# A change to a kernel

A Trainium2 kernel in raw Bass. Each change is traced through the code before it is run; then its result is given, and at the end why.

## The inputs

The reference program's inputs, by name, type and shape:

~~~text
L0_attn_x: float32 [2, 1024, 128]
L0_attn_Wq: float32 [128, 128]
L0_attn_bq: float32 [128]
L0_attn_Wk: float32 [128, 128]
L0_attn_bk: float32 [128]
L0_attn_Wv: float32 [128, 128]
L0_attn_bv: float32 [128]
L0_attn_Wo: float32 [128, 128]
L0_attn_bo: float32 [128]
L0_attn_attn_scale: float32 [1]
L0_ffn_gate_weight: float32 [32, 128]
L0_ffn_e_score_correction_bias: float32 [32]
L0_ffn_experts_gate_up: float32 [32, 128, 128]
L0_ffn_experts_down: float32 [32, 128, 64]
L0_ffn_shared_gate_w: float32 [128, 128]
L0_ffn_shared_up_w: float32 [128, 128]
L0_ffn_shared_down_w: float32 [128, 128]
~~~

## The kernel

This version passes the check below. Parts that the changes do not touch are left out, as marked.

~~~python
import concourse.bass as bass
from concourse import mybir
from concourse.alu_op_type import AluOpType as ALU
from contextlib import ExitStack
P = 128
B, T, C = 2, 1024, 128
HEADS, D = 16, 8
CHUNK = 64
E, I, TOP_K = 32, 64, 6
N_GROUP, TOPK_GROUP = 8, 4
ROUTE_SCALE = 2.5
EPS = 1e-5
BANK = 512
NTOK = B * T
NT = NTOK // P
NC = NTOK // BANK
KT = T // P
HG = 4
GPB = HEADS // HG
NG = B * GPB
STRIP = P // HG
NS = 3
NPAIR = E // 2
WIDE_G = N_GROUP + 8 - TOPK_GROUP
WIDE_E = E + 8 - TOP_K
NU = NPAIR + 1
ROWS_QK = 48
HALF_ROWS = 64
K_EXP = ROWS_QK + 3
PER_HALF = HG // 2
ONES = float.fromhex("0x1.007f000000000p+0")
PART_QT = ((3, 2, 1, 0), (6, 5, 4))
PART_KEYS = HG * KT // 2
def max_cells(part):
    units, last = [], KT - 1
    for qt in PART_QT[part]:
        n = T - P * qt
        first, second = min(n, BANK), n - min(n, BANK)
        for k0, m in ((P * qt, first), (P * qt + BANK, second)):
            if m == 2 * P:
                units.append([(j, qt, k0, m, j * m, k0 == P * qt) for j in range(2)])
            elif m > P:
                units += [[(j, qt, k0, m, 0, k0 == P * qt)] for j in range(2)]
    if part == 0:
        units.append([(j, q, P * last if q == last else P * q + BANK, P, b * 2 * P + j * P, q == last)
                      for b, q in enumerate((last, 3)) for j in range(2)])
    return units
def max_entries():
    entries, waiting = [], []
    for g in range(NG):
        for part in range(2):
            units = [("unit", g, part, cells, half_) for cells in max_cells(part) for half_ in range(2)]
            entries += units[0:TOP_AFTER] + waiting + units[TOP_AFTER:]
            waiting = [("top", g, part, None, None)]
    return entries + waiting
TOP_AFTER = 4
MAX_RING = 3
ENTRIES = max_entries()
NM = sum(2 * len(max_cells(part)) for part in range(2))
READS_THROUGH, TOPS_THROUGH = ([sum(e[0] == kind for e in ENTRIES[:k + 1]) for k in range(len(ENTRIES))]
                               for kind in ("unit", "top"))
FIRST_OF = {e[1]: k for k, e in reversed(list(enumerate(ENTRIES))) if e[0] == "unit"}
TOP_ENTRY = {(e[1], e[2]): k for k, e in enumerate(ENTRIES) if e[0] == "top"}
PART_STARTS = {next(k for k, e in enumerate(ENTRIES) if e[:3] == ("unit", g, part)) for g in range(NG) for part in range(2)}
LAST_OF = {(e[1], e[2]): k for k, e in enumerate(ENTRIES) if e[0] == "unit"}
def blocks():
    lower = [kt for pair in zip(range(KT - 1, KT // 2 - 1, -1), range(KT // 2 - 1, -1, -1)) for kt in pair]
    return [(kt, 0) for kt in lower] + [(kt, 1) for kt in range(KT - 1, KT // 2 - 1, -1)]
BLOCKS = blocks()
NB = len(BLOCKS)
LOWER = KT
QCOLS = [P * (kt + 1) - BANK if h else min(BANK, P * (kt + 1)) for kt, h in BLOCKS]
DIAGONAL = [kt // (KT // 2) == h for kt, h in BLOCKS]
NDIAG = sum(DIAGONAL)
DIAG_BEFORE = [sum(DIAGONAL[:c]) for c in range(NB)]
SLOTS = 4
def exp_units():
    return [(c, js) for c, m in enumerate(QCOLS) for js in (((0, 1),) if 2 * m <= BANK else ((0,), (1,)))]
EXPU = exp_units()
NE = len(EXPU)
EXPS_UP_TO = [sum(u[0] <= c for u in EXPU) for c in range(NB)]
PROJ_BANK = 6
RAW_SLOTS = 6
QUAD = 4
CB = 4
TAIL = ([("out", 0, t) for t in range(QUAD)] + [("turn", 0, 0), ("proj", 0, 0)]
        + [("out", 1, t) for t in range(QUAD)] + [("turn", 1, 0), ("x1T", 0, 0), ("proj", 1, 0), ("logit", 0, 0),
                                                  ("x1T", 1, 0), ("logit", 1, 0), ("comb", 0, 0), ("comb", 1, 0)])
FIRST_TAIL = ([("out", 0, t) for t in range(QUAD)] + [("turn", 0, 0), ("proj", 0, 0)]
              + [("out", 1, t) for t in range(QUAD)] + [("turn", 1, 0), ("x1T", 0, 0), ("logit", 0, 0), ("proj", 1, 0),
                                                        ("comb", 0, 0), ("x1T", 1, 0), ("logit", 1, 0), ("comb", 1, 0)])
TAILS = (FIRST_TAIL, TAIL)
TAIL_AT = dict(zip([*range(1, 15), 19, 21, 31, 32], range(len(TAIL))))
NORM_AT = (8, 15)
ROUTER_AT, ROUTER_SLICES = 22, 8
LAST = -3e38
POOL_RANK = {"first": 0, "split": 1, "values": 2, "unit": 3, "mask": 4}
BETWEEN_MASKS = [c for c in range(LOWER) if DIAGONAL[c]][:3]
def attention_order():
# ... lines 100 to 102 left out
    hop, rows_latency, load = 240, 6500, 7500
    LEAD = 1.5
# ... lines 105 to 149 left out
    def ready_e():
        k = i["e"]
        g, n = ev[k]
        c = EXPU[n][0]
        out = max(top_done.get((g, BLOCKS[c][1]), 1e18) + rows_latency, x_done.get(ev[k - 2], 1e18) if k >= 2 else 0)
        last = NB * g + c - SLOTS
        if last >= 0:
            out = max(out, v_done.get((last // NB, last % NB), 1e18) - 300)
        return out
    def ready_m():
        k = i["m"]
        kind, g, part, _, _ = ENTRIES[k]
        if k / (NM + 2) - i["e"] / NE > LEAD and i["e"] < len(ev):
            return 1e18
        out = m_done.get(k - MAX_RING, 0)
        if kind == "top":
            out = max(out, joined.get(g, 1e18) if part == 0 else m_done[LAST_OF[g, part]] + hop)
        if g >= NS:
            out = max(out, e_done.get((g - NS, NE - 1), 1e18) + load)
        return out
    def ready_v():
        g, c = vv[i["v"]]
        out = x_done.get((g, EXPS_UP_TO[c] - 1), 1e18)
        if DIAGONAL[c]:
            out = max(out, masked.get((g, c), 1e18))
        if c == 0:
            out = max(out, copied.get((g - 1, 1), 1e18))
        elif c == LOWER:
            out = max(out, copied.get((g, 0), 1e18))
        return out
    def ready_t():
        return tail_ready if i["m"] == len(mm) else 1e18
    while any(i[k] < len(s) for k, s in streams.items()):
        run_act(t)
        run_pool(t)
        ready = [(f(), rank, k) for rank, (k, f, s) in enumerate(
            (("t", ready_t, tt), ("m", ready_m, mm), ("e", ready_e, ev), ("v", ready_v, vv))) if i[k] < len(s)]
        now = [c for c in ready if c[0] <= t]
        others = [max(a[3], act) for a in act_todo] + [max(a[3], pool) for a in pool_todo]
        if not now and others and min(c[0] for c in ready) > min(others):
            run_act(min(others))
            run_pool(min(others))
            continue
        when, _, k = min(now, key=lambda c: c[1]) if now else min(ready)
        t = max(t, when)
        if k == "e":
            g, n = ev[i[k]]
            c, js = EXPU[n]
            cols = len(js) * QCOLS[c]
            t += cols / 2.4 + 150
            e_done[g, n] = t
            act_todo.append(("x", g, n, t + hop, 2 * cols / 1.2 + 150))
        elif k == "m":
            n = i[k]
            kind, g, part, cells, _ = ENTRIES[n]
            if kind == "unit":
                cols = sum(cell[3] for cell in cells)
                t += cols / 3.9 + 100 * sum(cell[5] for cell in cells)
                dve = max(dve, t + hop) + cols / 0.96 + 130
                m_done[n] = dve
                if n - 1 == LAST_OF[g, 0]:
                    dve += 150
                    joined[g] = dve + hop
            else:
                t += P / 2.4 + 60
                m_done[n] = t + hop + 600
                act_todo.append(("n", g, part, t + hop, 350))
            tail_ready = dve
        elif k == "t":
            kind, q, _ = FIRST_TAIL[i[k]]
            if kind == "x1T":
                masks_before.append(sum(x_done.get((g, EXPS_UP_TO[c] - 1), 1e18) <= t - 1500
                                        for g in range(NG) for c in range(NB) if DIAGONAL[c]))
            t += {"proj": 900, "logit": 400, "comb": 250}.get(kind, 250)
            tail_ready = t + lag[kind]
            if kind == "proj" and q == 0:
                x1_ready = t + 6200
            elif kind == "logit":
                routed = t + 9000
            elif kind == "comb":
                x1_ready = routed + 5500
            what, q, _ = FIRST_TAIL[i[k] + 1] if i[k] + 1 < len(FIRST_TAIL) else ("", 0, 0)
            if what == "x1T":
                tail_ready = max(tail_ready, x1_ready)
            elif what == "comb":
                tail_ready = max(tail_ready, routed)
            if kind in ("turn", "x1T", "logit", "comb"):
                act_todo.append(("t", 0, i[k], t + hop, 500))
        else:
            g, c = vv[i[k]]
            t += 4 * QCOLS[c] / 2.4 + 80
            v_done[g, c] = t
            if c == LOWER - 1:
                act_todo.append(("c", g, 0, t + hop, 590))
            elif c == NB - 1:
                act_todo.append(("c", g, 1, t + hop, 590))
        pe_order.append((k, *streams[k][i[k]]))
        i[k] += 1
    run_act(1e18)
    run_pool(1e18)
    return pe_order, act_order, pool_order, masks_before, t
def build(nc, a, out):
    f32, bf16, f32r = mybir.dt.float32, mybir.dt.bfloat16, mybir.dt.float32r
    ACT, AX = mybir.ActivationFunctionType, mybir.AxisListType
    ctx = ExitStack()
    with ctx:
        def sb(name, shape, dt):
            return ctx.enter_context(nc.sbuf_tensor(name, shape, dt))
        def sem(name):
            return ctx.enter_context(nc.semaphore(name))
        ident = sb("ident", [P, P], f32)
        ident_of = [sb(f"ident_of_{n}", [P, P], bf16) for n in range(2)]
        mask_of = [sb(f"mask_of_{n}", [P, P], bf16) for n in range(2)]
        wo = sb("wo", [P, C], f32)
        bq, bk, bqs = (sb(n, [P, 1], f32) for n in ("bq", "bk", "bqs"))
        scale = sb("scale", [P, 1], f32)
        bob, ebias = sb("bob", [P, C], f32), sb("ebias", [P, E], f32)
        gate_w = sb("gate_w", [P, E], f32)
        gate_hi, gate_lo = sb("gate_hi", [P, E], f32r), sb("gate_lo", [P, E], f32r)
        w_raw = sb("w_raw", [P, RAW_SLOTS, 2 * P], f32)
        w_hi, w_lo = (sb(n, [P, NU, 2 * P], f32r) for n in ("w_hi", "w_lo"))
        w_down = sb("w_down", [P, NU, P], f32)
        x = sb("x", [P, NT, C], f32)
        Vg = sb("Vg", [P, 2, KT, HG, STRIP], f32)
        rows_q = sb("rows_q", [P, NS, PER_HALF * T], bf16)
        rows_k = sb("rows_k", [P, NS, PER_HALF * T], bf16)
        comb_rows = sb("comb_rows", [P, CB, BANK], f32)
        combT = sb("combT", [E, NTOK], f32)
        mx = sb("mx", [P, 4 * PART_KEYS], f32)
        mh = sb("mh", [PART_KEYS, 2, 3, P], bf16)
        mr = sb("mr", [PART_KEYS, 2, P], f32)
        mn = sb("mn", [PART_KEYS, 2, P], f32)
        oT = sb("oT", [P, NG, T], f32)
        rec = sb("rec", [P, 2, HEADS], f32)
        stats = sb("stats", [P, NT, 6], f32)
        mv = sb("mv", [P, NT, 2], f32)
        ve, half, rstd = (sb(n, [P, NT], f32) for n in ("ve", "half", "rstd"))
        csum, cs2 = sb("csum", [P, KT], f32), sb("cs2", [P, KT], f32)
        with ExitStack() as early:
            def first(name, shape, dt):
                return early.enter_context(nc.sbuf_tensor(name, shape, dt))
            xT, V = first("xT", [P, NTOK], f32), first("V", [P, NT, C], f32)
            wq, wk, wv, bvr = (first(n, [P, C], f32) for n in ("wq", "wk", "wv", "bvr"))
            first("filler", [P, 4 * C], f32)
            probs = first("probs", [P, SLOTS, HG, BANK], f32)
        x1hi, x1lo = (sb(n, [P, NTOK], f32r) for n in ("x1hi", "x1lo"))
        att, attT = (sb(n, [P, QUAD * C], f32) for n in ("att", "attT"))
        sg, au, hh, moT = (sb(n, [P, 2, BANK], f32) for n in ("sg", "au", "hh", "moT"))
        yy = sb("yy", [P, 2, QUAD, C], f32)
        q32 = oT[:, 0, :].rearrange("p (s n) -> p s n", s=2)
        r32 = oT[:, 1, :].rearrange("p (s n) -> p s n", s=2)
        parts = oT[:, 2:8, :].rearrange("p a b -> p (a b)").bitcast(bf16).rearrange("p (s h n) -> p s h n", h=3,
                                                                                    n=BANK)
        work = oT[:, 0:GPB, :].rearrange("p a b -> p (a b)")
        at = [0]
        def piece_of(n):
            at[0] += n
            return work[:, at[0] - n:at[0]]
        sc, sfc, comb, ex = (piece_of(KT * E) for _ in range(4))
        comb3 = comb.rearrange("p (t e) -> p t e", e=E)
# ... lines 310 to 313 left out
        ps = ctx.enter_context(nc.psum_tensor("ps", [P, 8 * BANK], f32))
        def bank(n, cols=BANK, at=0):
            return ps[:, n * BANK + at:n * BANK + at + cols]
        wq_loaded = sem("wq_loaded")
        proj_loaded = sem("proj_loaded")
        xT_loaded = [sem(f"xT_loaded_{n}") for n in range(NC)]
        wv_loaded = sem("wv_loaded")
        mask_consts_loaded = sem("mask_consts_loaded")
        v_consts_loaded = sem("v_consts_loaded")
        tail_consts_loaded = sem("tail_consts_loaded")
        comb_stored = [sem(f"comb_stored_{n}") for n in range(NC)]
        comb_rows_loaded = [sem(f"comb_rows_loaded_{n}") for n in range(CB)]
        unit_loaded = [sem(f"unit_loaded_{n}") for n in range(RAW_SLOTS)]
        bq_scaled = sem("bq_scaled")
        proj_done = sem("proj_done")
        proj_copied = sem("proj_copied")
        split_steps = sem("split_steps")
        parts_ready = sem("parts_ready")
        parts_stored = [sem("parts_stored_0"), sem("parts_stored_1")]
        v_projected = sem("v_projected")
        v_ready = sem("v_ready")
        slot0_cleared = sem("slot0_cleared")
        slots_cleared = sem("slots_cleared")
        rows_loaded = [sem(f"rows_loaded_{n}") for n in range(NS)]
        max_rows_loaded = [[sem(f"max_rows_loaded_{part}_{n}") for n in range(NS)] for part in range(2)]
        max_scores = sem("max_scores")
        tops_ready = sem("tops_ready")
        max_read = sem("max_read")
        max_joined = sem("max_joined")
        max_stored = sem("max_stored")
        tops_copied = sem("tops_copied")
        max_split_steps = sem("max_split_steps")
        max_split = sem("max_split")
        exp_scores = sem("exp_scores")
        exps_ready = sem("exps_ready")
        values_ready = sem("values_ready")
        values_used = sem("values_used")
        output_copied = [sem("output_copied_0"), sem("output_copied_1")]
        unit_split_steps = sem("unit_split_steps")
        out_by_token = sem("out_by_token")
        sums_inverted = sem("sums_inverted")
        out_by_channel = sem("out_by_channel")
        projected = sem("projected")
        x_biased = sem("x_biased")
        consts_set = sem("consts_set")
        stats_ready = sem("stats_ready")
        moments_ready = sem("moments_ready")
        var_ready = sem("var_ready")
        rstd_ready = sem("rstd_ready")
        x1_normed = sem("x1_normed")
        x1_by_channel = sem("x1_by_channel")
        x1_high = sem("x1_high")
        gate_split = sem("gate_split")
# ... lines 367 to 385 left out
        def pairs(i):
            return i - (i + NU - 1) // NU
        def wait_read(eng, i):
            if i % NU:
                eng.wait_ge(gated_ready, pairs(i + 1))
            else:
                eng.wait_ge(hidden_ready, i + 1)
        MAX_BANK = 5
        VALUES = 4
        def max_bank(k):
            return MAX_BANK + k % MAX_RING
        def maxima_of(plane):
            of = mx[:, plane * PART_KEYS:(plane + 1) * PART_KEYS]
            return of, of.rearrange("p (j q) -> p j q", q=KT // 2)
        def wait_max_bank(pe, k):
            if ENTRIES[k][0] == "unit":
                pe.wait_ge(max_read, READS_THROUGH[k])
            else:
                pe.wait_ge(tops_copied, TOPS_THROUGH[k])
        ACC, BACK = 6, 7
        BACK_AT = {34: 0, 39: 1, 55: 2}
        SUM_AT = {at + 2: n for at, n in BACK_AT.items()}
        STORE_AT = {at + 9: n for at, n in SUM_AT.items() if n < NC - 2}
        ROOT_AT = {NORM_AT[0] + 1: (2, 2 * QUAD), NORM_AT[1] + 1: (3, 3 * QUAD),
                   **{at + 2: (4 + n, QUAD * n) for at, n in SUM_AT.items()}, NC * NU: (7, 3 * QUAD)}
        def tail_bank(b, k):
            which = k % 2 if b == 0 else 1
            return tail_read[which], bank(6 + which)
        def tail_count(b, k):
            return k // 2 + 1 if b == 0 else len(FIRST_TAIL) // 2 + k + 1
        def wait_step(eng, b, k):
            eng.wait_ge(tail_bank(b, k)[0], tail_count(b, k))
        def load_row_tensor(eng, g, which):
            b, r = g // GPB, slice((g % GPB) * STRIP, (g % GPB + 1) * STRIP)
            s, dst = g % NS, (rows_q, rows_k)[which]
            for half_ in range(2):
# ... lines 422 to 429 left out
                for row, n, src in spans:
                    eng.dma_start(dst[at + row:at + row + n, s, :], src).then_inc(rows_loaded[s], 16)
        ROWS_ALL = 12 * 16
        MAX_ROWS_ALL = 2 * 16
        pe_order, act_order, pool_order, masks_before, _ = attention_order()
        block = ctx.enter_context(nc.Block())
        @block.sync
        def _(sp):
            def load_chunk(n):
                sp.dma_start(xT[:, n * BANK:(n + 1) * BANK],
                             a["xT"][:, n * BANK:(n + 1) * BANK]).then_inc(xT_loaded[n], 16)
            load_chunk(0)
            sp.dma_start(wq[:, :], a["wqT"]).then_inc(wq_loaded, 16)
# ... lines 443 to 449 left out
            for of, name in ((ident_of, "ident_bf16"), (mask_of, "mask_qk")):
                for n in range(2):
                    src = a[name][n * HALF_ROWS:(n + 1) * HALF_ROWS, :].unsqueeze(0)
                    sp.dma_start(of[n][:, :], src.to_broadcast([2, HALF_ROWS, P])).then_inc(mask_consts_loaded, 16)
            sp.dma_start(bvr[:, :], a["bv"].to_broadcast([P, C])).then_inc(v_consts_loaded, 16)
            sp.dma_start(ident[:, :], a["ident"]).then_inc(v_consts_loaded, 16)
            def load_rows(g):
                if g == GPB:
                    sp.wait_ge(parts_stored[1], 16 * NC)
                load_row_tensor(sp, g, 0)
                load_row_tensor(sp, g, 1)
            def store_parts(n):
                q_or_k, n4 = n % 2, n // 2
                sp.wait_ge(parts_ready, n + 1)
                half_batch = slice((n4 % 2) * BANK, (n4 % 2 + 1) * BANK)
                sp.dma_start(scr[q_or_k, n4 // 2][:, :, half_batch].rearrange("h c t -> c h t"),
                             parts[:, n, :, :]).then_inc(parts_stored[n4 // 2], 16)
# ... lines 467 to 481 left out
            def load_unit(u):
                if u >= RAW_SLOTS:
                    sp.wait_ge(unit_split_steps, 2 * (u - RAW_SLOTS + 1))
                sp.dma_start(w_raw[:, u % RAW_SLOTS, :],
                             a["unitT"][:, u, 0:2 * P]).then_inc(unit_loaded[u % RAW_SLOTS], 16)
# ... lines 487 to 499 left out
            def store_output(n):
                sp.wait_ge(y_ready, QUAD * (n + 1))
                sp.dma_start(out[n * BANK:(n + 1) * BANK, :].rearrange("(t p) c -> p t c", p=P),
                             yy[:, n % 2, :, :]).then_inc(out_stored[n % 2], 16)
# ... lines 504 to 517 left out
                        u += 1
            sp.wait_ge(exp_scores, NE * (NG - 2))
            for n in range(NC):
                sp.wait_ge(comb_stored[n], 16)
                for u in range(NPAIR):
                    p, i = NPAIR * n + u, NU * n + 1 + u
                    if i in STORE_AT:
                        store_output(STORE_AT[i])
                    if p >= CB:
                        q = p - CB
                        sp.wait_ge(hidden_ready, q + q // NPAIR + 2)
                    for e in range(2):
                        sp.dma_start(comb_rows[e * I:(e + 1) * I, p % CB, :],
                                     a["weights"][2 * u + e:2 * u + e + 1, n * BANK:(n + 1) * BANK]
                                     .to_broadcast([I, BANK])).then_inc(comb_rows_loaded[p % CB], 16)
            store_output(NC - 2)
            store_output(NC - 1)
            for s in range(2):
                sp.wait_ge(out_stored[s], 16 * NC // 2)
        @block.gpsimd
        def _(pool):
            for s in range(1, NS):
                for at in (HALF_ROWS // 2, 3 * HALF_ROWS // 2):
                    pool.memset(rows_k[at:at + HALF_ROWS // 2, s, :].bitcast(f32), ONES).then_inc(slots_cleared, 1)
            pool.wait_ge(slots_cleared, 2 * (NS - 1))
            pool.memset(half[:, :], -0.5).then_inc(consts_set, 1)
            pool.memset(Vg[:, :, :, :, :], 0.0).then_inc(consts_set, 1)
            pool.wait_ge(consts_set, 2)
            pool.memset(Vg[:, :, :, :, D:D + 1], 1.0).then_inc(consts_set, 1)
            pool.wait_ge(consts_set, 3)
            def values(g):
                pool.wait_ge(v_consts_loaded, 16 * 2)
                pool.wait_ge(v_ready, 2 * (g // GPB + 1))
                if g >= 2:
                    pool.wait_ge(values_used, NB * (g - 1))
                c0 = (g % GPB) * STRIP
                src = V[:, (g // GPB) * KT:(g // GPB + 1) * KT, c0:c0 + STRIP]
                bias = bvr[:, c0:c0 + STRIP].rearrange("p (j d) -> p j d", d=D)
                pool.tensor_tensor(Vg[:, g % 2, :, :, 0:D], src.rearrange("p k (j d) -> p k j d", d=D),
                                   bias.unsqueeze(1).to_broadcast([P, KT, HG, D]), ALU.add).then_inc(values_ready, 1)
                pool.wait_ge(values_ready, g + 1)
            def mask(g, c):
                pool.wait_ge(exps_ready, NE * g + EXPS_UP_TO[c])
                at = QCOLS[c] - P
                v = probs[:, c % SLOTS, :, :]
                first_chunk = v[0:CHUNK, :, at:at + P].rearrange("p j (c t) -> p j c t", c=2)
                second_chunk = v[CHUNK:P, :, at + CHUNK:at + P]
                pool.affine_select(out=first_chunk, in_=first_chunk, compare_op=ALU.is_ge, fill=0.0, base=0,
                                   pattern=[[0, HG], [-2 * P, 2], [1, CHUNK]], channel_multiplier=-1).then_inc(squares_masked, 1)
                n = 2 * (NDIAG * g + DIAG_BEFORE[c])
                pool.wait_ge(squares_masked, n + 1)
                pool.affine_select(out=second_chunk, in_=second_chunk, compare_op=ALU.is_ge, fill=0.0, base=0,
                                   pattern=[[0, HG], [1, CHUNK]], channel_multiplier=-1).then_inc(squares_masked, 1)
                pool.wait_ge(squares_masked, n + 2)
            def split_unit(u):
                pool.wait_ge(unit_loaded[u % RAW_SLOTS], 16 * (u // RAW_SLOTS + 1))
                pool.tensor_copy(w_hi[:, u, :], w_raw[:, u % RAW_SLOTS, :]).then_inc(unit_split_steps, 1)
                pool.wait_ge(unit_split_steps, 2 * u + 1)
                pool.tensor_tensor(w_lo[:, u, :], w_raw[:, u % RAW_SLOTS, :], w_hi[:, u, :],
                                   ALU.subtract).then_inc(unit_split_steps, 1)
                pool.wait_ge(unit_split_steps, 2 * u + 2)
            def root(n, at, k):
                pool.wait_ge(var_ready, n + 1)
                pool.tensor_tensor(rstd[:, at:at + k], ve[:, at:at + k], half[:, at:at + k],
                                   ALU.pow).then_inc(rstd_ready, 1)
                pool.wait_ge(rstd_ready, n + 1)
# ... lines 584 to 596 left out
            def begin():
                values(0)
                pool.wait_ge(tail_consts_loaded, 16 * 5)
                pool.tensor_tensor(x[:, :, :], x[:, :, :], bob[:, :].unsqueeze(1).to_broadcast([P, NT, C]),
                                   ALU.add).then_inc(x_biased, 1)
                pool.wait_ge(x_biased, 1)
                values(1)
# ... lines 604 to 622 left out
        def _(act):
# ... lines 624 to 626 left out
            for n in range(2 * NC):
# ... lines 628 to 630 left out
                how = dict(scale=scale[:, 0:1], bias=bqs[:, 0:1]) if n % 2 == 0 else dict(bias=bk[:, 0:1])
                act.activation(q32[:, n % 2, :], bank(PROJ_BANK + n % 2), ACT.Identity, **how).then_inc(proj_copied, 1)
                act.activation(parts[:, n, 0, :], bank(PROJ_BANK + n % 2), ACT.Identity, **how).then_inc(proj_copied, 1)
            act.wait_ge(parts_stored[0], 16 * NC)
            act.wait_ge(slot0_cleared, 2)
            load_row_tensor(act, 0, 1)
            for n in range(NC):
                act.wait_ge(v_projected, n + 1)
                act.copy(V[:, 4 * n:4 * n + 4, :], bank(n).rearrange("p (t c) -> p t c", c=C)).then_inc(v_ready, 1)
            def exponentials(g, n):
                c, js = EXPU[n]
# ... lines 642 to 649 left out
                else:
                    src, dst = src[:, :, 0:cols], dst[:, :, js[0], :]
                act.activation(dst, src, ACT.Exp).then_inc(exps_ready, 1)
            def copy_top(g, part):
                k = TOP_ENTRY[g, part]
                if g >= 1:
                    act.wait_ge(max_split, 2 * g + part - 1)
                act.wait_ge(tops_ready, 2 * g + part + 1)
                act.activation(mn[:, part, :], bank(max_bank(k), P)[0:PART_KEYS, :], ACT.Copy,
                               scale=-1.0).then_inc(tops_copied, 1)
            def copy_output(g, h):
                act.wait_ge(values_used, NB * g + (NB if h else LOWER))
                act.copy(oT[:, g, h * BANK:(h + 1) * BANK], bank(VALUES)).then_inc(output_copied[h], 1)
            def tail_step(b, k):
                kind, q, _ = TAILS[b][k]
                n, (o, src) = 2 * b + q, tail_bank(b, k)
                if kind == "turn":
                    act.wait_ge(out_by_channel, n + 1)
                    act.copy(attT[:, :], src).then_inc(o, 1)
                elif kind == "x1T":
                    act.wait_ge(x1_by_channel, n + 1)
                    if n == 0:
                        act.wait_ge(values_ready, NG)
                    act.copy(x1hi[:, n * BANK:(n + 1) * BANK], src).then_inc(x1_high, 1)
                elif kind == "logit":
                    act.wait_ge(logits_ready, n + 1)
# ... lines 676 to 678 left out
                    if b == 0:
                        act.activation((first, second)[q], src[:, 0:QUAD * E], ACT.Exp, scale=-1.0).then_inc(o, 1)
                    elif q == 0:
                        act.copy(first, src[:, 0:QUAD * E]).then_inc(o, 1)
                    else:
                        act.activation(second, src[:, 0:QUAD * E], ACT.Exp, scale=-1.0).then_inc(o, 1)
                        k0 = TAIL.index(("logit", 0, 0))
                        act.wait_ge(tail_bank(b, k0)[0], tail_count(b, k0))
                        act.activation(first, first, ACT.Exp, scale=-1.0).then_inc(first_exps, 1)
                elif kind == "comb":
                    act.wait_ge(comb_by_expert, n + 1)
                    cols = slice(n * BANK, (n + 1) * BANK)
                    act.copy(combT[:, cols], src[0:E, :]).then_inc(o, 1)
                    act.wait_ge(o, tail_count(b, k))
                    act.dma_start(a["weights"][:, cols], combT[:, cols]).then_inc(comb_stored[n], 16)
# ... lines 694 to 702 left out
            def expert_sum(n):
                act.wait_ge(down_done, NU * (n + 1))
                if n >= 2:
                    act.wait_ge(sum_by_token, n - 1)
                act.copy(moT[:, n % 2, :], bank(ACC)).then_inc(sum_copied, 1)
            for i in range(NC * NU + 1):
                if i >= NU and i % NU == 2:
                    expert_sum(i // NU - 1)
                if i - 1 in TAIL_AT:
                    tail_step(1, TAIL_AT[i - 1])
                if i < NC * NU:
                    act.wait_ge(gates_ready, i + 1)
                    if i >= 2:
                        wait_read(act, i - 2)
                    act.activation(sg[:, i % 2, :], bank(i % 2), ACT.Silu).then_inc(silu_ready, 1)
            expert_sum(NC - 1)
        @block.vector
        def _(dve):
            for at in (HALF_ROWS // 2, 3 * HALF_ROWS // 2):
                dve.memset(rows_k[at:at + HALF_ROWS // 2, 0, :].bitcast(f32), ONES).then_inc(slot0_cleared, 1)
            for n in range(2 * NC):
                s = n % 2
                dve.wait_ge(proj_copied, 2 * n + 2)
                dve.tensor_tensor(r32[:, s, :], q32[:, s, :], parts[:, n, 0, :], ALU.subtract).then_inc(split_steps, 1)
                dve.wait_ge(split_steps, 2 * n + 1)
                dve.tensor_copy(parts[:, n, 1, :], r32[:, s, :]).then_inc(split_steps, 1)
                dve.wait_ge(split_steps, 2 * n + 2)
                dve.tensor_tensor(parts[:, n, 2, :], r32[:, s, :], parts[:, n, 1, :],
                                  ALU.subtract).then_inc(parts_ready, 1)
            def reduce(k):
                _, g, part, cells, half_ = ENTRIES[k]
                (j, qt, _, m, _, first), per = cells[0], len(cells)
                j += half_ * PER_HALF
                if g >= 1 and k in PART_STARTS:
                    dve.wait_ge(tops_ready, TOPS_THROUGH[k] if part else 2 * g - 1)
                dve.wait_ge(max_scores, READS_THROUGH[k])
                src = bank(max_bank(k), per * m).rearrange("p (j m) -> p j m", j=per)
                if per == 4:
                    at = PART_KEYS + KT // 2 * j + qt % (KT // 2)
                    src = src.rearrange("p (b j) m -> p b j m", b=2)
                    dst = mx[:, at:at + 2 * PART_KEYS].rearrange("p (b n) -> p b n", b=2)[:, :, 0:KT:KT // 2]
                else:
                    dst = maxima_of(part if first else 2)[1][:, j:j + per, qt % (KT // 2)]
                dve.tensor_reduce(dst, src, AX.X, ALU.max).then_inc(max_read, 1)
                if part == 1 and k == LAST_OF[g, 0] + 1:
                    dve.wait_ge(max_read, READS_THROUGH[k - 1])
                    dve.tensor_tensor(maxima_of(0)[0], maxima_of(0)[0], maxima_of(2)[0],
                                      ALU.max).then_inc(max_joined, 1)
            for k in range(len(ENTRIES)):
                if ENTRIES[k][0] == "unit":
                    reduce(k)
            dve.wait_ge(tail_consts_loaded, 16 * 5)
            dve.tensor_copy(gate_hi[:, :], gate_w[:, :]).then_inc(gate_split, 1)
            dve.wait_ge(gate_split, 1)
            dve.tensor_tensor(gate_lo[:, :], gate_w[:, :], gate_hi[:, :], ALU.subtract).then_inc(gate_split, 1)
            dve.wait_ge(x_biased, 1)
            steps = [0]
            def steps_before(n):
                steps[0] += n
                return steps[0] - n
            def output(b, k):
                _, q, i = TAILS[b][k]
                t, (done, src) = KT * b + QUAD * q + i, tail_bank(b, k)
                o = src.rearrange("p (h e) -> p h e", e=STRIP)
                dve.wait_ge(out_by_token, t + 1)
                dve.reciprocal(rec[:, t % 2, :], o[:, :, D]).then_inc(sums_inverted, 1)
                dve.wait_ge(sums_inverted, t + 1)
                if i == 0 and t:
                    dve.wait_ge(out_by_channel, 2 * b + q)
                if t == 0:
# ... lines 773 to 776 left out
            def residual(b, k):
                n, (done, src) = 2 * b + TAILS[b][k][1], tail_bank(b, k)
                dve.wait_ge(projected, n + 1)
                quad = x[:, QUAD * n:QUAD * (n + 1), :]
                dve.tensor_tensor(quad, src.rearrange("p (t c) -> p t c", c=C), quad, ALU.add).then_inc(done, 1)
            def statistics(b, k):
                n, (done, _) = 2 * b + TAILS[b][k][1], tail_bank(b, k)
                dve.wait_ge(done, tail_count(b, k))
                for t in range(QUAD * n, QUAD * (n + 1)):
                    dve.bn_stats(stats[:, t, :], x[:, t, :]).then_inc(stats_ready, 1)
            def aggregate(n, before):
                dve.wait_ge(stats_ready, before + QUAD)
                for t in range(QUAD * n, QUAD * (n + 1)):
                    dve.bn_aggr(mv[:, t, :], stats[:, t, :]).then_inc(moments_ready, 1)
                dve.wait_ge(moments_ready, before + QUAD)
                quad = slice(QUAD * n, QUAD * (n + 1))
                dve.tensor_scalar(ve[:, quad], mv[:, quad, 1], EPS, None, ALU.add).then_inc(var_ready, 1)
            def first_norm(n, before):
                dve.wait_ge(rstd_ready, before + 1)
                for t in range(QUAD * n, QUAD * (n + 1)):
                    dve.tensor_scalar(x[:, t, :], x[:, t, :], mv[:, t, 0:1], rstd[:, t:t + 1],
                                      ALU.subtract, ALU.mult).then_inc(x1_normed, 1)
            def x1_low(b, k):
                n, (done, src) = 2 * b + TAILS[b][k][1], tail_bank(b, k)
                dve.wait_ge(x1_high, n + 1)
                cols = slice(n * BANK, (n + 1) * BANK)
                dve.tensor_tensor(x1lo[:, cols], src, x1hi[:, cols], ALU.subtract).then_inc(done, 1)
            sc3, sfc3 = (v.rearrange("p (t e) -> p t e", e=E) for v in (sc, sfc))
            per = E // N_GROUP
            def router(b, n, lo, hi):
                tiles, flat = slice(lo, hi), slice(lo * E, hi * E)
                per_tile = hi - lo
                if n == 0:
# ... lines 810 to 813 left out
                    if b == 0:
                        dve.memset(gs[:, tiles, N_GROUP:], LAST).then_inc(router_steps, 1)
                        dve.memset(msk[:, tiles, E:], LAST).then_inc(router_steps, 1)
                        dve.wait_ge(router_steps, steps_before(2) + 2)
                    dve.tensor_scalar(ex[:, flat], ex[:, flat], 1.0, None, ALU.add).then_inc(router_steps, 1)
                    dve.wait_ge(router_steps, steps_before(1) + 1)
                    dve.reciprocal(sc[:, flat], ex[:, flat]).then_inc(router_steps, 1)
                    steps_before(1)
                elif n == 1:
                    dve.wait_ge(router_steps, steps_before(1))
                    dve.tensor_tensor(sfc3[:, tiles, :], sc3[:, tiles, :],
                                      ebias[:, :].unsqueeze(1).to_broadcast([P, per_tile, E]),
                                      ALU.add).then_inc(router_steps, 1)
                    dve.wait_ge(router_steps, steps_before(1))
                    dve.tensor_reduce(gs[:, tiles, 0:N_GROUP], sfc[:, flat].rearrange("p (t g e) -> p t g e", e=per, g=N_GROUP),
                                      AX.X, ALU.max).then_inc(router_steps, 1)
                elif n == 2:
                    dve.wait_ge(router_steps, steps_before(per_tile))
                    for t in range(lo, hi):
                        dve.max(g8[:, t, :], gs[:, t, 0:N_GROUP]).then_inc(router_steps, 1)
                elif n == 3:
                    dve.wait_ge(router_steps, steps_before(1))
                    dve.memset(g8[:, tiles, TOPK_GROUP:], LAST).then_inc(router_steps, 1)
                    dve.wait_ge(router_steps, steps_before(per_tile))
                    for t in range(lo, hi):
                        dve.match_replace(g_rest[:, t, :], g8[:, t, :], gs[:, t, :], LAST).then_inc(router_steps, 1)
                    dve.wait_ge(router_steps, steps_before(1))
                    dve.tensor_tensor(keep[:, tiles, :], gs[:, tiles, 0:N_GROUP], g_rest[:, tiles, 0:N_GROUP],
# ... lines 842 to 847 left out
                elif n == 4:
                    dve.wait_ge(router_steps, steps_before(per_tile))
                    for t in range(lo, hi):
                        dve.max(m8[:, t, :], msk[:, t, 0:E]).then_inc(router_steps, 1)
                elif n == 5:
                    dve.wait_ge(router_steps, steps_before(1))
                    dve.memset(m8[:, tiles, TOP_K:], LAST).then_inc(router_steps, 1)
                    dve.wait_ge(router_steps, steps_before(per_tile))
                    for t in range(lo, hi):
                        dve.match_replace(rest[:, t, :], m8[:, t, :], msk[:, t, :], LAST).then_inc(router_steps, 1)
                elif n == 6:
                    dve.wait_ge(router_steps, steps_before(1))
# ... lines 860 to 864 left out
                elif n == 7:
                    dve.wait_ge(router_steps, steps_before(1))
                    dve.tensor_reduce(csum[:, tiles], comb3[:, tiles, :], AX.X, ALU.add).then_inc(router_steps, 1)
                    dve.wait_ge(router_steps, steps_before(1))
                    dve.tensor_scalar(csum[:, tiles], csum[:, tiles], 1e-20, None, ALU.add).then_inc(router_steps, 1)
                    dve.wait_ge(router_steps, steps_before(1))
                    dve.reciprocal(cs2[:, tiles], csum[:, tiles]).then_inc(router_steps, 1)
# ... lines 872 to 909 left out
            def second_sum(n):
                dve.wait_ge(sum_by_token, n + 1)
                if n >= 2:
                    dve.wait_ge(out_stored[n % 2], 16 * (n // 2))
                dve.tensor_tensor(yy[:, n % 2, :, :], bank(BACK).rearrange("p (t c) -> p t c", c=C),
                                  x[:, QUAD * n:QUAD * (n + 1), :], ALU.add).then_inc(y_summed, 1)
            def second_norm(n, step):
                if step == 0:
# ... lines 918 to 955 left out
        def _(pe):
            def project_values(t):
                n = t // QUAD
                mm = pe.matmul(bank(n, P, t % QUAD * P), xT[:, t * P:(t + 1) * P], wv[:, :], start=True, stop=True)
                if t % QUAD == QUAD - 1:
                    mm.then_inc(v_projected, 1)
            pe.wait_ge(wq_loaded, 16)
            for n in range(2 * NC):
# ... lines 964 to 969 left out
                n4 = n // 2
                pe.matmul(bank(PROJ_BANK + n % 2), (wq, wk)[n % 2][:, :], xT[:, n4 * BANK:(n4 + 1) * BANK],
                          start=True, stop=True).then_inc(proj_done, 1)
                if n == 1:
                    pe.wait_ge(wv_loaded, 16)
# ... lines 975 to 978 left out
            project_values(NT - 1)
            def max_entry(k):
                kind, g, part, cells, half_ = ENTRIES[k]
                s = g % NS
                if k >= MAX_RING:
                    wait_max_bank(pe, k - MAX_RING)
                if kind == "top":
                    if g == 0:
                        pe.wait_ge(v_consts_loaded, 16 * 2)
                    if part == 0:
                        pe.wait_ge(max_joined, g + 1)
                    else:
                        pe.wait_ge(max_read, READS_THROUGH[LAST_OF[g, part]])
                    pe.transpose(bank(max_bank(k), P)[0:PART_KEYS, :], maxima_of(part)[0],
                                 ident[:, :]).then_inc(tops_ready, 1)
                    return
                if k == FIRST_OF[g]:
                    pe.wait_ge(rows_loaded[s], ROWS_ALL * (g // NS + 1))
                    if g == 0:
                        pe.wait_ge(mask_consts_loaded, 16 * 4)
                        pe.wait_ge(proj_copied, 4 * NC)
                r0 = half_ * HALF_ROWS
                for j, qt, k0, m, at, first in cells:
                    q = rows_q[r0:r0 + ROWS_QK, s, j * T + qt * P:j * T + (qt + 1) * P]
                    mm = pe.matmul(bank(max_bank(k), m, at), q,
                                   rows_k[r0:r0 + ROWS_QK, s, j * T + k0:j * T + k0 + m],
                                   start=True, stop=not first, tile_position=(r0, 0))
                    for piece, cols in ((0, CHUNK), (1, P)) if first else ():
                        mm = pe.matmul(bank(max_bank(k), cols, at), ident_of[piece][r0:r0 + HALF_ROWS, :],
                                       mask_of[piece][r0:r0 + HALF_ROWS, 0:cols], start=False, stop=piece == 1,
                                       tile_position=(r0, 0))
                mm.then_inc(max_scores, 1)
            def exp_unit(g, n):
                s = g % NS
                c, js = EXPU[n]
                (kt, upper), cols = BLOCKS[c], QCOLS[c]
                if n == 0 or c == LOWER and n == EXPS_UP_TO[c - 1]:
                    pe.wait_ge(max_rows_loaded[upper][s], MAX_ROWS_ALL * (g // NS + 1))
                if g == 0 and n < 2:
                    pe.wait_ge(v_ready, 2 * n + 2)
                if NE * g + n >= 2:
                    pe.wait_ge(exps_ready, NE * g + n - 1)
                for a_, j in enumerate(js):
                    for half_ in range(2):
                        r = slice(half_ * HALF_ROWS, half_ * HALF_ROWS + K_EXP)
                        q0 = j * T + upper * BANK
                        mm = pe.matmul(bank((n % 2) * 2 + half_, cols, a_ * cols),
                                       rows_k[r, s, j * T + kt * P:j * T + (kt + 1) * P],
                                       rows_q[r, s, q0:q0 + cols],
                                       start=True, stop=True, tile_position=(half_ * HALF_ROWS, 0))
                mm.then_inc(exp_scores, 1)
            def values(g, c):
# ... lines 1031 to 1040 left out
                for j in range(HG):
                    mm = pe.matmul(bank(VALUES, cols)[STRIP * j:STRIP * (j + 1), :],
                                   Vg[:, g % 2, kt, j, :], probs[:, c % SLOTS, j, 0:cols],
                                   start=c in (0, LOWER), stop=c in (LOWER - 1, NB - 1),
                                   tile_position=(0, STRIP * j), skip_group_check=True)
                mm.then_inc(values_used, 1)
            def tail_step(b, k):
                kind, q, i = TAILS[b][k]
                n, (done, dst) = 2 * b + q, tail_bank(b, k)
                if b == 0 and k < 2:
                    pe.wait_ge(max_read, NM * NG)
                    pe.wait_ge(tops_copied, 2 * NG)
                else:
# ... lines 1054 to 1096 left out
            def up(i):
                n, u = i // NU, i % NU
                cols = slice(n * BANK, (n + 1) * BANK)
                for half_, dst, ready in ((0, bank(i % 2), gates_ready), (1, bank(2 + i % 2), ups_ready)):
                    if i >= 2 and half_ == 0:
                        pe.wait_ge(silu_ready, i - 1)
                    if i >= 2 and half_ == 1:
                        wait_read(pe, i - 2)
                    w = slice(half_ * P, (half_ + 1) * P)
                    pe.matmul(dst, w_hi[:, u, w], x1hi[:, cols], start=True, stop=False)
                    pe.matmul(dst, w_hi[:, u, w], x1lo[:, cols], start=False, stop=False)
                    pe.matmul(dst, w_lo[:, u, w], x1hi[:, cols], start=False, stop=True).then_inc(ready, 1)
            for kind, g, n in pe_order:
                if kind == "e":
# ... lines 1111 to 1123 left out
            def down(i):
                n, u = i // NU, i % NU
                if i == 0:
                    pe.wait_ge(downs_loaded, 16)
                pe.wait_ge(hidden_ready, i + 1)
                if u == 0 and n >= 1:
                    pe.wait_ge(sum_copied, n)
                pe.matmul(bank(ACC), w_down[:, u, :], hh[:, i % 2, :], start=u == 0,
                          stop=u == NU - 1).then_inc(down_done, 1)
            def back(n):
                pe.wait_ge(sum_copied, n + 1)
                if n == 0:
                    wait_step(pe, 1, TAIL.index(("comb", 1, 0)))
                else:
                    pe.wait_ge(y_summed, n)
                for t in range(QUAD):
                    mm = pe.transpose(bank(BACK, P, t * P), moT[:, n % 2, t * P:(t + 1) * P], ident[:, :])
                mm.then_inc(sum_by_token, 1)
# ... lines 1142 to 1153 left out
def kernel(**inputs):
# ... lines 1155 to 1160 left out
    def by_depth(w):
        return w.reshape(GPB, HG, D, -1).transpose(0, 2, 1, 3).reshape(C, -1)
# ... lines 1163 to 1166 left out
    at = np.arange(P)
# ... lines 1168 to 1185 left out
    for name, array in arrays.items():
        array = np.ascontiguousarray(array)
        feeds[f"in_{name}"] = array
        a[name] = nc.dram_tensor(f"in_{name}", array.shape, mb.dt.from_np(array.dtype), kind="ExternalInput").ap()
    a["scratch"] = nc.dram_tensor("scratch", (2, B, 3, C, T), mb.dt.bfloat16).ap()
    a["weights"] = nc.dram_tensor("weights", (E, NTOK), mb.dt.float32).ap()
    out = nc.dram_tensor("out", (NTOK, C), mb.dt.float32, kind="ExternalOutput").ap()
# ... lines 1193 to 1196 left out
~~~

## The check

Each version is built for the chip and then run in the instruction-level simulator with its race detector on. The run must end, and the outputs must be finite and agree with the reference within bounds. A version can fail by a data race, a semaphore race, a deadlock, NaN or inf, wrong values, a read of memory that it has not written, or a refusal by the build. The simulator fills memory that was never written with NaN and refuses most reads of bytes that still belong to an earlier tile.

## Change 1, to the kernel above

~~~diff
--- before.py
+++ after.py
@@ -45,6 +45,9 @@
         units.append([(j, q, P * last if q == last else P * q + BANK, P, b * 2 * P + j * P, q == last)
                       for b, q in enumerate((last, 3)) for j in range(2)])
     return units
+def masked_by_sum(cell):
+    _, _, _, m, _, first = cell
+    return first and m > 2 * P
 def max_entries():
     entries, waiting = [], []
     for g in range(NG):
@@ -204,8 +207,8 @@
             kind, g, part, cells, _ = ENTRIES[n]
             if kind == "unit":
                 cols = sum(cell[3] for cell in cells)
-                t += cols / 3.9 + 100 * sum(cell[5] for cell in cells)
-                dve = max(dve, t + hop) + cols / 0.96 + 130
+                t += cols / 3.9 + 100 * sum(cell[5] and not masked_by_sum(cell) for cell in cells)
+                dve = max(dve, t + hop) + cols / 0.96 + 130 + 40 * masked_by_sum(cells[0])
                 m_done[n] = dve
                 if n - 1 == LAST_OF[g, 0]:
                     dve += 150
@@ -260,6 +263,7 @@
         ident = sb("ident", [P, P], f32)
         ident_of = [sb(f"ident_of_{n}", [P, P], bf16) for n in range(2)]
         mask_of = [sb(f"mask_of_{n}", [P, P], bf16) for n in range(2)]
+        mask_row, summed = sb("mask_row", [P, BANK], f32), sb("summed", [P, 2, BANK], f32)
         wo = sb("wo", [P, C], f32)
         bq, bk, bqs = (sb(n, [P, 1], f32) for n in ("bq", "bk", "bqs"))
         scale = sb("scale", [P, 1], f32)
@@ -339,6 +343,7 @@
         max_scores = sem("max_scores")
         tops_ready = sem("tops_ready")
         max_read = sem("max_read")
+        mask_row_set = sem("mask_row_set")
         max_joined = sem("max_joined")
         max_stored = sem("max_stored")
         tops_copied = sem("tops_copied")
@@ -540,6 +545,13 @@
                 for at in (HALF_ROWS // 2, 3 * HALF_ROWS // 2):
                     pool.memset(rows_k[at:at + HALF_ROWS // 2, s, :].bitcast(f32), ONES).then_inc(slots_cleared, 1)
             pool.wait_ge(slots_cleared, 2 * (NS - 1))
+            pool.memset(mask_row[:, P:BANK], 0.0).then_inc(mask_row_set, 1)
+            pool.wait_ge(mask_row_set, 1)
+            pool.wait_ge(mask_consts_loaded, 16 * 4)
+            for n in range(2):
+                rows = slice(n * HALF_ROWS, (n + 1) * HALF_ROWS)
+                pool.tensor_copy(mask_row[rows, 0:P], mask_of[n][rows, :]).then_inc(mask_row_set, 1)
+            pool.wait_ge(mask_row_set, 3)
             pool.memset(half[:, :], -0.5).then_inc(consts_set, 1)
             pool.memset(Vg[:, :, :, :, :], 0.0).then_inc(consts_set, 1)
             pool.wait_ge(consts_set, 2)
@@ -743,7 +755,15 @@
                     dst = mx[:, at:at + 2 * PART_KEYS].rearrange("p (b n) -> p b n", b=2)[:, :, 0:KT:KT // 2]
                 else:
                     dst = maxima_of(part if first else 2)[1][:, j:j + per, qt % (KT // 2)]
-                dve.tensor_reduce(dst, src, AX.X, ALU.max).then_inc(max_read, 1)
+                if masked_by_sum(cells[0]):
+                    if k == FIRST_OF[0]:
+                        dve.wait_ge(mask_row_set, 3)
+                    if k >= 2:
+                        dve.wait_ge(max_read, READS_THROUGH[k - 2])
+                    dve.tensor_tensor_reduce(summed[:, k % 2, 0:m], bank(max_bank(k), m), mask_row[:, 0:m], 1.0, LAST,
+                                             ALU.add, ALU.max, dst).then_inc(max_read, 1)
+                else:
+                    dve.tensor_reduce(dst, src, AX.X, ALU.max).then_inc(max_read, 1)
                 if part == 1 and k == LAST_OF[g, 0] + 1:
                     dve.wait_ge(max_read, READS_THROUGH[k - 1])
                     dve.tensor_tensor(maxima_of(0)[0], maxima_of(0)[0], maxima_of(2)[0],
@@ -1000,10 +1020,11 @@
                 r0 = half_ * HALF_ROWS
                 for j, qt, k0, m, at, first in cells:
                     q = rows_q[r0:r0 + ROWS_QK, s, j * T + qt * P:j * T + (qt + 1) * P]
+                    by_product = first and not masked_by_sum((j, qt, k0, m, at, first))
                     mm = pe.matmul(bank(max_bank(k), m, at), q,
                                    rows_k[r0:r0 + ROWS_QK, s, j * T + k0:j * T + k0 + m],
-                                   start=True, stop=not first, tile_position=(r0, 0))
-                    for piece, cols in ((0, CHUNK), (1, P)) if first else ():
+                                   start=True, stop=not by_product, tile_position=(r0, 0))
+                    for piece, cols in ((0, CHUNK), (1, P)) if by_product else ():
                         mm = pe.matmul(bank(max_bank(k), cols, at), ident_of[piece][r0:r0 + HALF_ROWS, :],
                                        mask_of[piece][r0:r0 + HALF_ROWS, 0:cols], start=False, stop=piece == 1,
                                        tile_position=(r0, 0))
~~~

### Trace

**Step 1. The hunks, in order.**
- `masked_by_sum(cell)`: a pure predicate, true when `first and m > 2 * P`.
- `attention_order`: changed costs for PE and DVE in the "m" stream only. This can move entries of `pe_order`, `act_order`, `pool_order` and `masks_before`.
- New SBUF tensors: `mask_row` [128, 512] f32 and `summed` [128, 2, 512] f32, which is 2048 + 4096 bytes per partition.
- New semaphore `mask_row_set`.
- Pool prologue: one memset, a wait on `mask_consts_loaded`, two copies, and waits for 1 and 3.
- DVE `reduce`: `tensor_tensor_reduce` for masked-by-sum cells, with a wait on `mask_row_set` and one on `max_read`.
- PE `max_entry`: mask matmuls are dropped for those cells, and `stop` follows.

**Step 2. Which cells change.** Part 0, qt=3 has n=640, first=512, second=128. The 512 piece gives two single-cell units; the 128 piece goes to the four-cell unit. qt=2 has 512 and 256, qt=1 has 512 and 384, qt=0 has 512 and 512. Second pieces have `k0 == P * qt` false. Part 1: qt=6 has m=256 as a pair, qt=5 has 384, qt=4 has 512. True cells are therefore the first pieces of 512 or 384, always alone in their unit. Could `masked_by_sum(cells[0])` on DVE disagree with the per-cell test on PE? Only in a mixed unit. The four-cell unit holds m=128 and the pairs hold m=256, so all their cells are false. The two sides agree.

**Step 3. The unit numbers.** Part 0 has 2+3+4+4+1 = 14 cell lists, part 1 has 1+2+2 = 5, so NM = 38. For g=0, k=0..27 are part 0, k=28..31 start part 1, k=32 is the top, and k=33..38 finish. k=39..42 open g=1, and k=43 is the next top.

**Step 4. PE group flags.** For k=0 the one matmul has `start=True, stop=not by_product` = True, and `mm.then_inc(max_scores, 1)` hangs on it. With by_product true, stop is False and piece 1 stops the group, as before. All m columns of the bank are written by the starting matmul. One increment per unit remains, so `max_scores` counts do not move.

**Step 5. Is the mask the same one?** The product adds, for piece n, `ident_of[n]` transposed times `mask_of[n]`: query row 64n+r receives mask row 64n+r. `mask_of[n]` holds source rows 64n..64n+63 twice, on partitions 0..63 and 64..127. The new copy takes `mask_of[0][0:64]` and `mask_of[1][64:128]`, giving mask rows 0..127 on their own partitions. Score rows are query partitions 0..127 for either `half_`, because the row tile selects contraction rows, not output rows. The alignment holds.

The product used only columns 0..63 for piece 0, while the copy takes 128. Are columns 64..127 zero for queries 0..63? The array's construction is left out. Pool's `affine_select` states the relation: first-chunk keys lose second-chunk queries through `-2 * P`, while second-chunk keys with first-chunk queries are untouched. Those pairs are allowed, so a full mask is zero there. Columns 128..511 come from the 0.0 memset.

**Step 6. Who writes `mask_row` before DVE reads it?** Memset increments to 1; the copies bring it to 3. Memset columns 128..511 and copied columns 0..127 are disjoint. The sources wait for `mask_consts_loaded` at 64, and the SP loop issues exactly 2×2 DMAs of 16 each, so only the full total passes. DVE waits for 3 only at `k == FIRST_OF[0]`. The reversed dict leaves the smallest k, which is 0, and entry 0 is qt=3, m=512, masked by sum. The wait is really issued before any read, and later DVE instructions follow it.

**Step 7. `summed` slots.** k=0 and 1 use slots 0 and 1. k=2 waits for `READS_THROUGH[0]` = 1. Does a top between break it? k=34 uses slot 0; k-2=32 is the top, `READS_THROUGH[32]` = 32, covering units 0..31, including k=30, the previous slot-0 writer. k=33 waits on `READS_THROUGH[31]` = 32 and covers k=31. At the end, k-2 also bounds every earlier entry of the same parity. `max_read` is raised by DVE alone, one per unit, so the value has a single meaning.

**Step 8. The destination in `mx`.** For j=1, half_=1, j becomes 3; the slice `[:, 3:4, qt % 4]` is [128, 1], one accumulator value. Starting from `LAST` with max, allowed scores replace it. Reuse against PE transposes keeps the `tops_ready` wait at `PART_STARTS`, placed before the branch. The join still waits for `READS_THROUGH[k - 1]`, and PE's part-1 transpose waits for `max_read`. The accumulator is the result that the completion increment must cover; it is attached to this instruction.

**Step 9. Legality.** One input is PSUM and the other is SBUF, so the Trainium skill's PSUM page, which allows at most one PSUM tensor input to a VectorE instruction, is met. Output and accumulator are f32 in SBUF. Scale 1.0 leaves the sum alone. Pool's copies touch SBUF only, from bf16 to f32. The bank is read within 512 columns, after `max_scores`; its next PE write waits for k's `max_read` through `wait_max_bank`.

**Step 10. Space.** Constants through the gates come to 3088 bytes. w_raw, w_hi/lo and w_down add 49664, giving 52752. x and Vg bring 69136; rows 93712; comb_rows and combT 110096; mx, mh, mr and mn 113936; oT 146704; the small statistics 147536. The early block is 16384+2048+2048+32768 = 53248, larger than the 40960 printed for its later reuse. That totals 200784; with 6144 more it is 206928. The Trainium skill's SBUF page puts usable space near 208 KiB, 212992 bytes. Roughly 6000 bytes remain; the printed totals fit. Relative placement inside the early block is unchanged.

**Step 11. Can the Pool wait deadlock?** SP issues the mask loads before `load_rows` and `store_parts`; lines 443 to 449 are left out. Printed SP lines before them wait on nothing. Pool's new wait needs only those DMAs, and DVE's needs only Pool. No cycle appears.

**Step 12. Can the changed order deadlock?** ACT's first `x1T` waits for `values_ready` at NG, and Pool's `values(7)` needs `values_used` at NB×6. If the faster "m" stream let the tail start too early, ACT would block its own exponentials. `ready_m` refuses an entry more than `LEAD` = 1.5 groups ahead. The last entry near 8 groups needs about 6.5 groups of exponentials, and `ready_e` demands values within `SLOTS` blocks. Group 5's values are then already in PE order. This is structural, not a timing accident. The order helpers `run_act` and `run_pool` are left out.

**Step 13. Weighing.** The riskiest new access is the double-buffered write to `summed` beside the `mask_row` read; `READS_THROUGH[k - 2]` and the wait for 3 close both. Residual doubt lies in the unseen mask array and the instruction's builder form. The forecast is a clean run with values in bounds.

Verdict before the run: it passes the check (chance of passing: 80 in 100).

### Result

The version passed the check. It also gave the right result on a Trainium2 chip.

## Why change 1 passed

A near version failed with a data race:

~~~text
RaceCondition: Serialization hazard (Pool instruction with Q7 core 0 writing SBUF partitions 32-47 then Pool instruction with Q7 core 2 writing SBUF partitions 32-47): the earlier instruction is Pool instruction #7 and engine Pool is only synchronized with Pool instructions through #4 when the current instruction issues; two Q7 cores both reading, or both writing, the same 16 SBUF partitions at the same time can corrupt data and hang the Pool engine (seen on trn2 hardware). Make the Pool engine wait for the earlier instruction's completion before it issues the current one.
Earlier instruction:
[cut]
~~~

From that version to this one:

~~~diff
--- before.py
+++ after.py
@@ -545,10 +545,12 @@
                 for at in (HALF_ROWS // 2, 3 * HALF_ROWS // 2):
                     pool.memset(rows_k[at:at + HALF_ROWS // 2, s, :].bitcast(f32), ONES).then_inc(slots_cleared, 1)
+            pool.wait_ge(slots_cleared, 2 * (NS - 1))
             pool.memset(mask_row[:, P:BANK], 0.0).then_inc(mask_row_set, 1)
+            pool.wait_ge(mask_row_set, 1)
             pool.wait_ge(mask_consts_loaded, 16 * 4)
             for n in range(2):
                 rows = slice(n * HALF_ROWS, (n + 1) * HALF_ROWS)
                 pool.tensor_copy(mask_row[rows, 0:P], mask_of[n][rows, :]).then_inc(mask_row_set, 1)
-            pool.wait_ge(slots_cleared, 2 * (NS - 1))
+            pool.wait_ge(mask_row_set, 3)
             pool.memset(half[:, :], -0.5).then_inc(consts_set, 1)
             pool.memset(Vg[:, :, :, :, :], 0.0).then_inc(consts_set, 1)
@@ -757,4 +759,6 @@
                     if k == FIRST_OF[0]:
                         dve.wait_ge(mask_row_set, 3)
+                    if k >= 2:
+                        dve.wait_ge(max_read, READS_THROUGH[k - 2])
                     dve.tensor_tensor_reduce(summed[:, k % 2, 0:m], bank(max_bank(k), m), mask_row[:, 0:m], 1.0, LAST,
                                              ALU.add, ALU.max, dst).then_inc(max_read, 1)
~~~

The easiest place to break is the Pool prologue. The `rows_k` memsets start at partitions 32 and 96, while `pool.memset(mask_row[:, P:BANK], 0.0)` starts at 0. Counting Q7 cores from the start partition, core 0 of a memset starting at 32 writes 32-47, and core 2 of the `mask_row` memset writes the same 32-47. The buffers differ, but the partitions are the same.

The near version put `pool.wait_ge(slots_cleared, 2 * (NS - 1))` after the mask copies, so nothing held the `mask_row` memset back. Its message names exactly core 0 then core 2 on 32-47. The earlier instruction is likely a `rows_k` memset at 32, since the text is cut. Here the wait stands before the `mask_row` memset.

The same mapping makes the other two waits matter. `mask_row_set` at 1 separates the memset from the copy starting at 64, where core 0 takes 64-79 after core 4 did. `mask_row_set` at 3 separates that copy from the `half` memset. The two copies use disjoint partitions. No run shows either of these two waits missing alone.

The deciding rule comes from the message and the settled core counting. On DVE, `READS_THROUGH[k - 2]` orders reuse of `summed`; its absence has no shown failure of its own.

The trace in hindsight. The forecast was right, but no step closed the Q7 core hazard. Step 6 settled only data overlap, "disjoint", and step 13 named `summed` as riskiest; the near run failed first in the Pool prologue. Step 10 is false: "the small statistics 147536" should be 147600 (128 + 384 + 128 + 192 + 64 = 896 bytes added to 146704). So "200784" is 200848 and "206928" is 206992, leaving somewhat under 6000 bytes of about 208 KiB. Steps 5, 11 and 12 rested partly on left-out lines: the mask array, the early SP lines, `run_act` and `run_pool`. The pass settles the doubts about the mask values, the space, the builder form and the changed order for this version.

To carry over. When Pool instructions are added beside others with a different start partition, map each to Q7 cores from its own start partition, and look for a completion wait wherever two different cores touch the same 16 partitions, even in different buffers.
